# A change to a kernel

A Trainium2 kernel in Tile. Each change is traced through the code before it is run; then its result is given, and at the end why.

## The reference

~~~python
import numpy as np
import jax
import jax.numpy as jnp
def _softmax(x, axis=-1):
    return jax.nn.softmax(x, axis=axis)
def _gelu(x):
    return jax.nn.gelu(x, approximate=True)
def _silu(x):
    return jax.nn.silu(x)
def _sigmoid(x):
    return jax.nn.sigmoid(x)
def _layernorm(x, axis=-1, eps=1e-5):
    m = jnp.mean(x, axis=axis, keepdims=True)
    v = jnp.var(x, axis=axis, keepdims=True)
    return (x - m) / jnp.sqrt(v + eps)
def _scatter_add(tgt, idx, src, axis=0):
    return tgt.at[idx].add(src)
def _segment_sum(src, seg, n):
    return jax.ops.segment_sum(src, seg, n)
kernel_name = 'mk_adj_preln_d1_adj_1024_03d2e8'
def setup_inputs(seed: int = 0):
    np.random.seed(seed)
    _w = jnp.asarray
    def _rec_inputs():
        import jax
        import jax.numpy as jnp
        _gk = jax.random.key(seed)
        x = 7.22e-05 + 1 * jax.random.normal(jax.random.fold_in(_gk, 1), (3327, 1024), jnp.float32)
        _a = jax.random.bernoulli(jax.random.fold_in(_gk, 2), 0.00240457, (3327, 3327))
        _a = jnp.logical_or(_a, jnp.swapaxes(_a, -1, -2))
        _a = jnp.logical_or(_a, jnp.eye(3327, dtype=bool))
        adj = _a.astype(jnp.int32)
        return x, adj
    x, adj = _rec_inputs()
    def _L0_gnn_setup():
        import jax, jax.numpy as jnp
        import numpy as np
        N, D, O = (8192, 1024, 1024)
        key = jax.random.key(seed)
        ks = jax.random.split(key, 6)
        s = 1.0 / np.sqrt(D)
        x = jax.random.normal(ks[0], (N, D), dtype=jnp.float32)
        adj = jax.random.randint(ks[1], (N, N), 0, 2, dtype=jnp.int32)
        Wf = jax.random.normal(ks[2], (D, D), dtype=jnp.float32) * s
        Wg = jax.random.normal(ks[3], (D, D), dtype=jnp.float32) * s
        W = jax.random.normal(ks[4], (D, O), dtype=jnp.float32) * s
        bf = jnp.zeros((D,), dtype=jnp.float32)
        bg = jnp.zeros((D,), dtype=jnp.float32)
        bW = jnp.zeros((O,), dtype=jnp.float32)
        return {'x': x, 'adj': adj, 'Wf': Wf, 'bf': bf, 'Wg': Wg, 'bg': bg, 'W': W, 'bW': bW}
    _L0_gnn_all = _L0_gnn_setup()
    _L0_gnn_in = {k: v for k, v in _L0_gnn_all.items() if k in ('Wf', 'bf', 'Wg', 'bg', 'W', 'bW', )}
    del _L0_gnn_all
    return {
        "x": x,
        "adj": adj,
        "L0_gnn_Wf": _L0_gnn_in["Wf"],
        "L0_gnn_bf": _L0_gnn_in["bf"],
        "L0_gnn_Wg": _L0_gnn_in["Wg"],
        "L0_gnn_bg": _L0_gnn_in["bg"],
        "L0_gnn_W": _L0_gnn_in["W"],
        "L0_gnn_bW": _L0_gnn_in["bW"],
    }
def reference(x, adj, L0_gnn_Wf, L0_gnn_bf, L0_gnn_Wg, L0_gnn_bg, L0_gnn_W, L0_gnn_bW):
    import jax
    import jax.numpy as jnp
    def _L0_gnn_ref(x, adj, Wf, bf, Wg, bg, W, bW):
        import jax, jax.numpy as jnp
        import numpy as np
        N, D, O = (8192, 1024, 1024)
        NEG = jnp.float32(-9000000000000000.0)
        f = x @ Wf + bf
        g = x @ Wg + bg
        e = jax.nn.relu(f @ g.T)
        scores = jnp.where(adj > 0, e, NEG)
        attention = jax.nn.softmax(scores, axis=1)
        x_W = x @ W + bW
        return attention @ x_W
    h = jnp.maximum(_layernorm(x, axis=-1), 0.0)
    x = x + _L0_gnn_ref(h, adj, L0_gnn_Wf, L0_gnn_bf, L0_gnn_Wg, L0_gnn_bg, L0_gnn_W, L0_gnn_bW)
    return x
~~~

## The kernel

This version passes the check below.

~~~python
from contextlib import ExitStack
import concourse.bass as bass
import concourse.tile as tile
from concourse import mybir
from concourse.masks import make_identity
from concourse._compat import with_exitstack
FP = mybir.dt.float32
I32 = mybir.dt.int32
AF = mybir.ActivationFunctionType
ALU = mybir.AluOpType
AX = mybir.AxisListType
PSUM = bass.MemoryType.PSUM
DRAM = bass.MemoryType.DRAM
NEG = -9000000000000000.0
BIG = 3.0e38
EPS = 1e-5
@with_exitstack
def kernel_body(
    ctx: ExitStack,
    tc: tile.TileContext,
    x: bass.AP,
    adj: bass.AP,
    Wf: bass.AP,
    bf: bass.AP,
    Wg: bass.AP,
    bg: bass.AP,
    W: bass.AP,
    bW: bass.AP,
    out: bass.AP,
):
    nc = tc.nc
    N, D = x.shape
    O = W.shape[1]
    P = 128
    CB = 512
    KD = D // P
    NT = (N + P - 1) // P
    NB = (N + CB - 1) // CB
    TPB = CB // P
    OH = O // CB
    R = 2
    def rows(t):
        return min(P, N - t * P)
    def cols(b):
        return min(CB, N - b * CB)
    const = ctx.enter_context(tc.tile_pool(name="const", bufs=1))
    big = ctx.enter_context(tc.tile_pool(name="big", bufs=1))
    dram = ctx.enter_context(tc.tile_pool(name="dram", bufs=1, space=DRAM))
    ident = const.tile([P, P], FP, name="ident")
    make_identity(nc, ident)
    eps = const.tile([P, 1], FP, name="eps")
    nc.gpsimd.memset(eps, EPS)
    bf_sb = const.tile([P, KD], FP, name="bf_sb")
    bg_sb = const.tile([P, KD], FP, name="bg_sb")
    T = [big.tile([P, KD, cols(b)], FP, name=f"T{b}") for b in range(NB)]
    xw_d = [dram.tile([rows(t), O], FP, name=f"xw_d{t}") for t in range(NT)]
    fT_d = [dram.tile([P, KD, rows(t)], FP, name=f"fT_d{t}") for t in range(NT)]
    with tc.tile_pool(name="weights", bufs=2) as wpool:
        def load_weight(w, name):
            w_sb = wpool.tile([P, KD, w.shape[1]], FP, tag="w", name=name)
            for k in range(KD):
                nc.gpsimd.dma_start(w_sb[:, k, :], w[k * P : (k + 1) * P, :])
            return w_sb
        with tc.tile_pool(name="ln", bufs=3) as ln, tc.tile_pool(name="lnc", bufs=1) as lnc, tc.tile_pool(
            name="p_tr", bufs=3, space=PSUM
        ) as p_tr, tc.tile_pool(name="p_xw", bufs=4, space=PSUM) as p_xw:
            bW_sb = lnc.tile([P, O], FP, name="bW_sb")
            def normed_T(t):
                n = rows(t)
                xt = ln.tile([P, D], FP, name="xt")
                nc.sync.dma_start(xt[:n], x[t * P : t * P + n, :])
                st = ln.tile([P, D // CB, 6], FP, name="st")
                for c in range(D // CB):
                    nc.vector.bn_stats(st[:n, c, :], xt[:n, c * CB : (c + 1) * CB])
                mv = ln.tile([P, 2], FP, name="mv")
                nc.vector.bn_aggr(mv[:n], st[:n])
                rstd = ln.tile([P, 1], FP, name="rstd")
                nc.scalar.activation(rstd[:n], mv[:n, 1:2], AF.Sqrt, bias=eps[:n])
                nc.vector.reciprocal(rstd[:n], rstd[:n])
                nc.vector.tensor_scalar(
                    xt[:n], xt[:n], mv[:n, 0:1], rstd[:n], op0=ALU.subtract, op1=ALU.mult
                )
                b, c0 = t // TPB, (t % TPB) * P
                for k0 in range(0, KD, 4):
                    ps = p_tr.tile([P, 4, P], FP, name="ps_tr")
                    for k in range(4):
                        nc.tensor.transpose(
                            ps[:, k, :n], xt[:n, (k0 + k) * P : (k0 + k + 1) * P], ident[:n, :n]
                        )
                    nc.scalar.activation(T[b][:, k0 : k0 + 4, c0 : c0 + n], ps[:, :, :n], AF.Relu)
            def xw_rows(t):
                n = rows(t)
                b, c0 = t // TPB, (t % TPB) * P
                xw = ln.tile([P, O], FP, name="xw")
                for o in range(OH):
                    ps = p_xw.tile([P, CB], FP, name="ps_xw")
                    for k in range(KD):
                        nc.tensor.matmul(
                            ps[:n],
                            T[b][:, k, c0 : c0 + n],
                            W_sb[:, k, o * CB : (o + 1) * CB],
                            start=(k == 0),
                            stop=(k == KD - 1),
                        )
                    nc.vector.tensor_add(
                        xw[:n, o * CB : (o + 1) * CB], ps[:n], bW_sb[:n, o * CB : (o + 1) * CB]
                    )
                nc.sync.dma_start(xw_d[t], xw[:n])
            W_sb = load_weight(W, "W_sb")
            nc.gpsimd.dma_start(bW_sb, bass.AP(tensor=bW.tensor, offset=bW.offset, ap=[[0, P], [1, O]]))
            nc.gpsimd.dma_start(bf_sb, bf.rearrange("(k p) -> p k", p=P))
            nc.gpsimd.dma_start(bg_sb, bg.rearrange("(k p) -> p k", p=P))
            Wf_sb = load_weight(Wf, "Wf_sb")
            normed_T(0)
            for t in range(NT):
                if t + 1 < NT:
                    normed_T(t + 1)
                xw_rows(t)
        with tc.tile_pool(name="stage", bufs=2) as stage, tc.tile_pool(
            name="p_fg", bufs=8, space=PSUM
        ) as p_fg:
            def project_T(b, w_sb, bias):
                n = cols(b)
                s = stage.tile([P, KD, CB], FP, name="s")
                for d in range(KD):
                    ps = p_fg.tile([P, CB], FP, name="ps_fg")
                    for k in range(KD):
                        nc.tensor.matmul(
                            ps[:, :n],
                            w_sb[:, k, d * P : (d + 1) * P],
                            T[b][:, k, :],
                            start=(k == 0),
                            stop=(k == KD - 1),
                        )
                    nc.scalar.activation(s[:, d, :n], ps[:, :n], AF.Identity, bias=bias[:, d : d + 1])
                return s
            for b in range(NB):
                s = project_T(b, Wf_sb, bf_sb)
                for t in range(b * TPB, min(NT, (b + 1) * TPB)):
                    c0 = (t % TPB) * P
                    nc.sync.dma_start(fT_d[t], s[:, :, c0 : c0 + rows(t)])
            Wg_sb = load_weight(Wg, "Wg_sb")
            for b in range(NB):
                s = project_T(b, Wg_sb, bg_sb)
                nc.vector.tensor_copy(T[b], s[:, :, : cols(b)])
    fpool = ctx.enter_context(tc.tile_pool(name="fT", bufs=2))
    spool = ctx.enter_context(tc.tile_pool(name="scores", bufs=2))
    ptpool = ctx.enter_context(tc.tile_pool(name="PT", bufs=1))
    apool = ctx.enter_context(tc.tile_pool(name="adj", bufs=3))
    mpool = ctx.enter_context(tc.tile_pool(name="limit", bufs=2))
    xwpool = ctx.enter_context(tc.tile_pool(name="xw", bufs=4))
    opool = ctx.enter_context(tc.tile_pool(name="res", bufs=2))
    small = ctx.enter_context(tc.tile_pool(name="small", bufs=4))
    p_s = ctx.enter_context(tc.tile_pool(name="p_s", bufs=2, space=PSUM))
    p_t = ctx.enter_context(tc.tile_pool(name="p_t", bufs=2, space=PSUM))
    p_o = ctx.enter_context(tc.tile_pool(name="p_o", bufs=1, space=PSUM))
    def attention(t):
        n = rows(t)
        fT = fpool.tile([P, KD, P], FP, name="fT")
        nc.sync.dma_start(fT[:, :, :n], fT_d[t])
        S = spool.tile([P, N], FP, name="S")
        mx = small.tile([P, NB], FP, name="mx")
        for b in range(NB):
            w = cols(b)
            a = apool.tile([P, CB], I32, name="a")
            nc.gpsimd.dma_start(a[:n, :w], adj[t * P : t * P + n, b * CB : b * CB + w])
            lim = mpool.tile([P, CB], FP, name="lim")
            nc.vector.tensor_scalar(lim[:n, :w], a[:n, :w], 0.0, BIG, op0=ALU.is_gt, op1=ALU.mult)
            nc.vector.tensor_scalar(lim[:n, :w], lim[:n, :w], NEG, None, op0=ALU.add)
            ps = p_s.tile([P, CB], FP, name="ps_s")
            for k in range(KD):
                nc.tensor.matmul(
                    ps[:n, :w], fT[:, k, :n], T[b][:, k, :], start=(k == 0), stop=(k == KD - 1)
                )
            sb = S[:n, b * CB : b * CB + w]
            nc.vector.scalar_tensor_tensor(sb, ps[:n, :w], 0.0, lim[:n, :w], op0=ALU.max, op1=ALU.min)
            nc.vector.tensor_reduce(mx[:n, b : b + 1], sb, AX.X, ALU.max)
        nmx = small.tile([P, 1], FP, name="nmx")
        nc.vector.tensor_reduce(nmx[:n], mx[:n], AX.X, ALU.max, negate=True)
        rs = small.tile([P, 1], FP, name="rs")
        nc.scalar.activation(S[:n], S[:n], AF.Exp, bias=nmx[:n], accum_out=rs[:n])
        nc.vector.reciprocal(rs[:n], rs[:n])
        return S, rs
    def transpose(t, S, PT):
        n = rows(t)
        c0 = (t % R) * P
        for g, j0 in enumerate(range(0, NT, 4)):
            js = range(j0, min(NT, j0 + 4))
            ps = p_t.tile([P, 4, P], FP, name="ps_t")
            for j in js:
                nc.tensor.transpose(
                    ps[: rows(j), j - j0, :n], S[:n, j * P : j * P + rows(j)], ident[:n, :n]
                )
            full = sum(rows(j) == P for j in js)
            for m, i0, i1 in ((P, 0, full), (rows(js[-1]), full, len(js))):
                if i1 > i0:
                    to, of = PT[:m, j0 + i0 : j0 + i1, c0 : c0 + n], ps[:m, i0:i1, :n]
                    if g % 2:
                        nc.scalar.copy(to, of)
                    else:
                        nc.vector.tensor_copy(to, of)
    def output(ts, PT, rss):
        acc = {
            (t, o): p_o.tile([P, CB], FP, name=f"acc{t % R}_{o}") for t in ts for o in range(OH)
        }
        for j in range(NT):
            m = rows(j)
            xw = xwpool.tile([P, O], FP, name="xw2")
            nc.sync.dma_start(xw[:m], xw_d[j])
            for t in ts:
                n = rows(t)
                c0 = (t % R) * P
                for o in range(OH):
                    nc.tensor.matmul(
                        acc[t, o][:n],
                        PT[:m, j, c0 : c0 + n],
                        xw[:m, o * CB : (o + 1) * CB],
                        start=(j == 0),
                        stop=(j == NT - 1),
                    )
        for t in ts:
            n = rows(t)
            r = opool.tile([P, O], FP, name="r")
            nc.gpsimd.dma_start(r[:n], x[t * P : t * P + n, :])
            for o in range(OH):
                ro = r[:n, o * CB : (o + 1) * CB]
                nc.vector.scalar_tensor_tensor(
                    ro, acc[t, o][:n], rss[t][:n], ro, op0=ALU.mult, op1=ALU.add
                )
            nc.gpsimd.dma_start(out[t * P : t * P + n, :], r[:n])
    S, rss = {}, {}
    PT = None
    for t in range(NT + 1):
        if t < NT:
            S[t], rss[t] = attention(t)
        if t:
            u = t - 1
            if u % R == 0:
                PT = ptpool.tile([P, NT, R * P], FP, name="PT")
            transpose(u, S[u], PT)
            if u % R == R - 1 or u == NT - 1:
                output(range(u - u % R, u + 1), PT, rss)
_INS = [
    "x", "adj", "L0_gnn_Wf", "L0_gnn_bf", "L0_gnn_Wg", "L0_gnn_bg", "L0_gnn_W", "L0_gnn_bW",
]
def kernel(**inputs):
    import numpy as _np
    import concourse.bacc as _bacc
    import concourse.tile as _tile
    from concourse import mybir as _mybir
    from concourse.bass_utils import run_bass_kernel_spmd as _run
    nc = _bacc.Bacc("TRN2", target_bir_lowering=False, num_devices=1)
    arrays, args = {}, []
    for name in _INS:
        a = _np.ascontiguousarray(inputs[name])
        arrays[f"in_{name}_dram"] = a
        args.append(nc.dram_tensor(f"in_{name}_dram", a.shape, _mybir.dt.from_np(a.dtype), kind="ExternalInput").ap())
    x = arrays["in_x_dram"]
    args.append(nc.dram_tensor("out_0_dram", x.shape, _mybir.dt.from_np(x.dtype), kind="ExternalOutput").ap())
    with _tile.TileContext(nc) as tc:
        kernel_body(tc, *args)
    r = _run(nc, [arrays], core_ids=[0])
    return r.results[0]["out_0_dram"]
~~~

## The check

Each version is built for the chip and then run in the instruction-level simulator with its race detector on. The run must end, and the outputs must be finite and agree with the reference within bounds. A version can fail by a data race, a semaphore race, a deadlock, NaN or inf, wrong values, a read of memory that it has not written, or a refusal by the build. The simulator fills memory that was never written with NaN and refuses most reads of bytes that still belong to an earlier tile. Tile gives a tile its slot at its first write; tiles of one tag take their slots in the order in which the code first writes them, while other ready work may be reordered; a deadlock over slots is found when the kernel is built.

## Change 1, to the kernel above

~~~diff
--- before.py
+++ after.py
@@ -2,7 +2,7 @@
 import concourse.bass as bass
 import concourse.tile as tile
 from concourse import mybir
-from concourse.masks import make_identity
+from concourse.masks import make_identity, make_upper_triangular
 from concourse._compat import with_exitstack
 FP = mybir.dt.float32
 I32 = mybir.dt.int32
@@ -14,8 +14,15 @@
 NEG = -9000000000000000.0
 BIG = 3.0e38
 EPS = 1e-5
+BF = mybir.dt.bfloat16
+SEG = 16
+KM = 40
+NBIN = 64
+CAPS = [37, 25, 23, 22, 21, 21, 20, 20, 19, 19, 18, 18, 17, 17, 17, 16, 16, 15, 15, 15, 14, 14, 13, 13, 12, 11]
+ONE_CHUNK = 20
+AHEAD = 3
 @with_exitstack
-def kernel_body(
+def dense_path(
     ctx: ExitStack,
     tc: tile.TileContext,
     x: bass.AP,
@@ -240,6 +247,409 @@
             transpose(u, S[u], PT)
             if u % R == R - 1 or u == NT - 1:
                 output(range(u - u % R, u + 1), PT, rss)
+@with_exitstack
+def edge_path(ctx: ExitStack, tc: tile.TileContext, x, adj, Wf, bf, Wg, bg, W, bW, out, flag):
+    nc = tc.nc
+    N, D = x.shape
+    O = W.shape[1]
+    P = 128
+    CB = 512
+    KD = D // P
+    NT = (N + P - 1) // P
+    OH = O // CB
+    SW = -(-N // SEG)
+    PW = 44
+    def rows(t):
+        return min(P, N - t * P)
+    const = ctx.enter_context(tc.tile_pool(name="const", bufs=1))
+    wts = ctx.enter_context(tc.tile_pool(name="wts", bufs=1))
+    dram = ctx.enter_context(tc.tile_pool(name="dram", bufs=1, space=DRAM))
+    hd = dram.tile([N, D], FP, name="hd")
+    pd = dram.tile([N, PW], I32, name="pd")
+    ident = const.tile([P, P], FP, name="ident")
+    make_identity(nc, ident)
+    eps = const.tile([P, 1], FP, name="eps")
+    nc.gpsimd.memset(eps, EPS)
+    iotak = const.tile([P, KM], FP, name="iotak")
+    nc.gpsimd.iota(iotak, pattern=[[1, KM]], base=0, channel_multiplier=0, allow_small_or_imprecise_dtypes=True)
+    ones3 = const.tile([3, P], BF, name="ones3")
+    nc.gpsimd.memset(ones3, 1.0)
+    sel3 = const.tile([3, 3], FP, name="sel3")
+    make_identity(nc, sel3)
+    bads = const.tile([P, NT + 2], FP, name="bads")
+    nc.gpsimd.memset(bads, 0.0)
+    A_sb = wts.tile([P, KD, D], FP, name="A_sb")
+    u_sb = wts.tile([P, D], FP, name="u_sb")
+    c_sb = wts.tile([P, 1], FP, name="c_sb")
+    v3 = wts.tile([3, D], BF, name="v3")
+    bW3 = wts.tile([3, O], BF, name="bW3")
+    def split3(pool, to, of):
+        n = of.shape[1]
+        rest = pool.tile([3, n], FP, name="rest")
+        nc.vector.tensor_copy(rest, of)
+        part = pool.tile([3, n], BF, name="part")
+        acc = pool.tile([3, n], FP, name="part_acc")
+        for i in range(3):
+            nc.vector.tensor_copy(part, rest)
+            if i == 0:
+                nc.vector.tensor_scalar(acc, part, sel3[:, 0:1], None, op0=ALU.mult)
+            else:
+                nc.vector.scalar_tensor_tensor(acc, part, sel3[:, i : i + 1], acc, op0=ALU.mult, op1=ALU.add)
+            if i < 2:
+                nc.vector.tensor_sub(rest, rest, part)
+        nc.vector.tensor_copy(to, acc)
+    with ExitStack() as part1:
+        pool1 = lambda name, bufs, **kw: part1.enter_context(tc.tile_pool(name=name, bufs=bufs, **kw))
+        c1 = pool1("c1", 1)
+        wrow = pool1("wrow", 2)
+        wT = pool1("wT", 2)
+        ln = pool1("ln", 3)
+        apool = pool1("adj", 2)
+        kpool = pool1("key", 2)
+        cpool = pool1("cand", 2)
+        p_tr = pool1("p_tr", 2, space=PSUM)
+        p_mm = pool1("p_mm", 2, space=PSUM)
+        p_small = pool1("p_small", 2, space=PSUM)
+        iotaj = c1.tile([P, N], FP, name="iotaj")
+        nc.gpsimd.iota(iotaj, pattern=[[1, N]], base=1, channel_multiplier=0, allow_small_or_imprecise_dtypes=True)
+        iotad = c1.tile([P, NBIN], FP, name="iotad")
+        nc.gpsimd.iota(iotad, pattern=[[1, NBIN]], base=0, channel_multiplier=0, allow_small_or_imprecise_dtypes=True)
+        tri = c1.tile([P, P], BF, name="tri")
+        make_upper_triangular(nc, tri, val=1.0, diag=False)
+        onesb = c1.tile([P, P], BF, name="onesb")
+        nc.gpsimd.memset(onesb, 1.0)
+        onesd = c1.tile([P, NBIN], FP, name="onesd")
+        nc.gpsimd.memset(onesd, 1.0)
+        pay = c1.tile([P, NT, PW], I32, name="pay")
+        nc.gpsimd.iota(pay[:, :, KM : KM + 1], pattern=[[P, NT], [0, 1]], base=0, channel_multiplier=1)
+        deg = c1.tile([P, NT], FP, name="deg")
+        cnt = c1.tile([P, NT], FP, name="cnt")
+        rp = c1.tile([P, NT], FP, name="rp")
+        oh = c1.tile([P, NT, NBIN], BF, name="oh")
+        nc.gpsimd.memset(deg, 1.0)
+        nc.gpsimd.memset(cnt, 1.0)
+        nc.gpsimd.memset(rp, 0.0)
+        nc.gpsimd.memset(oh[:, NT - 1, :], 0.0)
+        def normed(t):
+            n = rows(t)
+            xt = ln.tile([P, D], FP, name="xt")
+            nc.sync.dma_start(xt[:n], x[t * P : t * P + n, :])
+            st = ln.tile([P, D // CB, 6], FP, name="st")
+            for c in range(D // CB):
+                nc.vector.bn_stats(st[:n, c, :], xt[:n, c * CB : (c + 1) * CB])
+            mv = ln.tile([P, 2], FP, name="mv")
+            nc.vector.bn_aggr(mv[:n], st[:n])
+            rstd = ln.tile([P, 1], FP, name="rstd")
+            nc.scalar.activation(rstd[:n], mv[:n, 1:2], AF.Sqrt, bias=eps[:n])
+            nc.vector.reciprocal(rstd[:n], rstd[:n])
+            nmr = ln.tile([P, 1], FP, name="nmr")
+            nc.vector.scalar_tensor_tensor(nmr[:n], mv[:n, 0:1], -1.0, rstd[:n], op0=ALU.mult, op1=ALU.mult)
+            nc.scalar.activation(xt[:n], xt[:n], AF.Relu, bias=nmr[:n], scale=rstd[:n])
+            nc.sync.dma_start(hd[t * P : t * P + n, :], xt[:n])
+        cum = {}
+        def edges(t):
+            n = rows(t)
+            a = apool.tile([P, N], I32, name="a")
+            nc.sync.dma_start(a[:n], adj[t * P : t * P + n, :])
+            r = kpool.tile([P, N], FP, name="r")
+            nc.scalar.activation(r[:n], a[:n], AF.Relu, accum_out=deg[:n, t : t + 1])
+            nc.gpsimd.tensor_mul(r[:n], r[:n], iotaj[:n])
+            cand = cpool.tile([P, SEG * 8], FP, name="cand")
+            for s in range(SEG):
+                nc.vector.max(cand[:n, s * 8 : s * 8 + 8], r[:n, s * SW : min(N, (s + 1) * SW)])
+            pos = cpool.tile([P, SEG * 8], BF, name="pos")
+            nc.vector.tensor_scalar(
+                pos[:n], cand[:n], 0.0, None, op0=ALU.is_gt, op1=ALU.add, accum_out=cnt[:n, t : t + 1]
+            )
+            lst = cpool.tile([P, KM], FP, name="lst")
+            for i in range(0, KM, 8):
+                nc.vector.max(lst[:n, i : i + 8], cand[:n])
+                if i + 8 < KM:
+                    nc.vector.match_replace(cand[:n], lst[:n, i : i + 8], cand[:n], 0.0)
+            nc.vector.tensor_scalar(lst[:n], lst[:n], float(N), 1.0, op0=ALU.min, op1=ALU.max)
+            nc.vector.tensor_scalar(pay[:n, t, :KM], lst[:n], -1.0, None, op0=ALU.add)
+            dg = cpool.tile([P, 1], FP, name="dg")
+            nc.vector.tensor_scalar(dg[:n], deg[:n, t : t + 1], float(NBIN - 1), None, op0=ALU.min)
+            nc.vector.tensor_copy(pay[:n, t, KM + 1 : KM + 2], dg[:n])
+            nc.vector.tensor_scalar(oh[:n, t, :], iotad[:n], dg[:n], None, op0=ALU.is_equal)
+            ps = p_small.tile([P, NBIN], FP, name="ps_pre")
+            nc.tensor.matmul(ps, tri, oh[:, t, :], start=True, stop=(t == 0))
+            new = cpool.tile([P, NBIN], BF, name="cum")
+            if t:
+                nc.tensor.matmul(ps, onesb, cum[t - 1], start=False, stop=True)
+                nc.vector.tensor_add(new, cum[t - 1], oh[:, t, :])
+            else:
+                nc.vector.tensor_copy(new, oh[:, t, :])
+            cum[t] = new
+            hit = cpool.tile([P, NBIN], FP, name="hit")
+            nc.vector.scalar_tensor_tensor(
+                hit[:n], ps[:n], 1.0, oh[:n, t, :], op0=ALU.mult, op1=ALU.mult, accum_out=rp[:n, t : t + 1]
+            )
+        def transposed(to, of):
+            for g in range(0, KD, 4):
+                ps = p_tr.tile([P, 4, P], FP, name="ps_tr")
+                for k in range(4):
+                    nc.tensor.transpose(ps[:, k, :], of[:, (g + k) * P : (g + k + 1) * P], ident)
+                nc.scalar.copy(to[:, g : g + 4, :], ps)
+        WgT = c1.tile([P, KD, D], FP, name="WgT")
+        bfT = c1.tile([P, KD], FP, name="bfT")
+        bgT = c1.tile([P, KD], FP, name="bgT")
+        bgr = c1.tile([P, KD, P], FP, name="bgr")
+        nc.gpsimd.dma_start(bfT, bf.rearrange("(k p) -> p k", p=P))
+        nc.gpsimd.dma_start(bgT, bg.rearrange("(k p) -> p k", p=P))
+        nc.vector.tensor_copy(bgr, bgT[:, :, None].to_broadcast([P, KD, P]))
+        def load_Wg(c):
+            wr = wrow.tile([P, D], FP, name="wr")
+            nc.sync.dma_start(wr, Wg[c * P : (c + 1) * P, :])
+            transposed(WgT[:, :, c * P : (c + 1) * P], wr)
+        def make_A(c):
+            wr = wrow.tile([P, D], FP, name="wr")
+            nc.sync.dma_start(wr, Wf[c * P : (c + 1) * P, :])
+            WfT = wT.tile([P, KD, P], FP, name="WfT")
+            transposed(WfT, wr)
+            for o in range(OH):
+                ps = p_mm.tile([P, CB], FP, name="ps_A")
+                for k in range(KD):
+                    nc.tensor.matmul(
+                        ps, WfT[:, k, :], WgT[:, k, o * CB : (o + 1) * CB], start=(k == 0), stop=(k == KD - 1)
+                    )
+                nc.scalar.copy(A_sb[:, c, o * CB : (o + 1) * CB], ps)
+            ps = p_small.tile([P, P], FP, name="ps_u")
+            for k in range(KD):
+                nc.tensor.matmul(ps, bgr[:, k, :], WfT[:, k, :], start=(k == 0), stop=(k == KD - 1))
+            nc.scalar.copy(u_sb[:, c * P : (c + 1) * P], ps)
+        def make_rows():
+            bf3 = c1.tile([P, KD, 3], FP, name="bf3")
+            nc.vector.tensor_copy(bf3, bfT[:, :, None].to_broadcast([P, KD, 3]))
+            bWf = c1.tile([3, O], FP, name="bWf")
+            nc.gpsimd.dma_start(bWf, bass.AP(tensor=bW.tensor, offset=bW.offset, ap=[[0, 3], [1, O]]))
+            for o in range(OH):
+                ps = p_mm.tile([P, CB], FP, name="ps_A")
+                for k in range(KD):
+                    nc.tensor.matmul(
+                        ps[:3], bf3[:, k, :], WgT[:, k, o * CB : (o + 1) * CB], start=(k == 0), stop=(k == KD - 1)
+                    )
+                split3(c1, v3[:, o * CB : (o + 1) * CB], ps[:3])
+                split3(c1, bW3[:, o * CB : (o + 1) * CB], bWf[:, o * CB : (o + 1) * CB])
+            ps = p_small.tile([P, P], FP, name="ps_u")
+            for k in range(KD):
+                nc.tensor.matmul(ps[:, 0:1], bgr[:, k, :], bfT[:, k : k + 1], start=(k == 0), stop=(k == KD - 1))
+            nc.scalar.copy(c_sb, ps[:, 0:1])
+        for t in range(NT):
+            edges(t)
+            normed(t)
+            if t < KD:
+                load_Wg(t)
+            elif t < 2 * KD:
+                make_A(t - KD)
+            elif t == 2 * KD:
+                make_rows()
+        ps = p_small.tile([P, NBIN], FP, name="ps_pre")
+        nc.tensor.matmul(ps, onesb, cum[NT - 1], start=True, stop=True)
+        incl = c1.tile([P, NBIN], FP, name="incl")
+        nc.vector.tensor_tensor_scan(incl, onesd, ps, 0.0, op0=ALU.mult, op1=ALU.add)
+        nc.vector.tensor_scalar(incl, incl, -1.0, float(N), op0=ALU.mult, op1=ALU.add)
+        above = kpool.tile([P, N], FP, name="r")[:, : NT * NBIN].rearrange("p (t d) -> p t d", d=NBIN)
+        nc.vector.tensor_mul(above, oh, incl[:, None, :].to_broadcast([P, NT, NBIN]))
+        rank = c1.tile([P, NT], FP, name="rank")
+        nc.vector.tensor_reduce(rank, above, AX.X, ALU.add)
+        ranki = c1.tile([P, NT], I32, name="ranki")
+        nc.vector.tensor_add(ranki, rank, rp)
+        for t in range(NT):
+            n = rows(t)
+            ins = nc.gpsimd.indirect_dma_start(
+                out=pd[:, :],
+                out_offset=bass.IndirectOffsetOnAxis(ap=ranki[:n, t : t + 1], axis=0),
+                in_=pay[:n, t, :],
+                in_offset=None,
+            )
+            tc.declare_no_dep(ins.ins, group="ranked", reason="other rows")
+            tc.add_to_no_dep_group("ranked", ins.ins)
+        ne = c1.tile([P, NT], FP, name="ne")
+        nc.vector.tensor_tensor(ne, deg, cnt, op=ALU.not_equal)
+        nc.vector.tensor_reduce(bads[:, NT : NT + 1], ne, AX.X, ALU.max)
+        nc.vector.tensor_scalar(ne, deg, 1.0, None, op0=ALU.is_lt)
+        nc.vector.tensor_reduce(bads[:, NT + 1 : NT + 2], ne, AX.X, ALU.max)
+    W_sb = ctx.enter_context(tc.tile_pool(name="W", bufs=1)).tile([P, KD, O], FP, name="W_sb")
+    nc.sync.dma_start(W_sb, W.rearrange("(k p) o -> p k o", p=P))
+    psp = ctx.enter_context(tc.tile_pool(name="ps", bufs=3))
+    gpool = ctx.enter_context(tc.tile_pool(name="G", bufs=23))
+    hpool = ctx.enter_context(tc.tile_pool(name="hp", bufs=2))
+    hTpool = ctx.enter_context(tc.tile_pool(name="hT", bufs=1))
+    ypool = ctx.enter_context(tc.tile_pool(name="y", bufs=2))
+    yTpool = ctx.enter_context(tc.tile_pool(name="yT", bufs=1))
+    xpool = ctx.enter_context(tc.tile_pool(name="xp", bufs=2))
+    jpool = ctx.enter_context(tc.tile_pool(name="junk", bufs=1))
+    small = ctx.enter_context(tc.tile_pool(name="small", bufs=3))
+    p_q = ctx.enter_context(tc.tile_pool(name="p_q", bufs=2, space=PSUM))
+    p_t = ctx.enter_context(tc.tile_pool(name="p_t", bufs=2, space=PSUM))
+    p_o = ctx.enter_context(tc.tile_pool(name="p_o", bufs=2, space=PSUM))
+    def gather(to, table, idx):
+        nc.gpsimd.indirect_dma_start(
+            out=to,
+            out_offset=None,
+            in_=table,
+            in_offset=bass.IndirectOffsetOnAxis(ap=idx, axis=0),
+        )
+    def transposed2(to, of, n):
+        for g in range(0, KD, 4):
+            ps = p_t.tile([P, 4, P], FP, name="ps_t")
+            for k in range(4):
+                nc.tensor.transpose(ps[:, k, :n], of[:n, (g + k) * P : (g + k + 1) * P], ident[:n, :n])
+            nc.scalar.copy(to[:, g : g + 4, :n], ps[:, :, :n])
+    def times(pool, name, lT, w_sb, b3, n):
+        halves = []
+        for o in range(OH):
+            ps = pool.tile([P, CB], FP, name=f"{name}{o if pool is p_q else ''}")
+            for k in range(KD):
+                nc.tensor.matmul(ps[:n], lT[:, k, :n], w_sb[:, k, o * CB : (o + 1) * CB], start=(k == 0), stop=False)
+            nc.tensor.matmul(ps[:n], ones3[:, :n], b3[:, o * CB : (o + 1) * CB], start=False, stop=True)
+            halves.append(ps)
+        return halves
+    st = {}
+    def prepare(s):
+        n = rows(s)
+        e = st[s] = {"n": n}
+        pi = e["pi"] = psp.tile([P, PW], I32, name="pi")
+        nc.sync.dma_start(pi[:n], pd[s * P : s * P + n, :])
+        hp = hpool.tile([P, D], FP, name="hp")
+        gather(hp[:n], hd[:, :], pi[:n, KM : KM + 1])
+        hT = hTpool.tile([P, KD, P], FP, name="hT")
+        transposed2(hT, hp, n)
+        q = p_q.tile([P, D], FP, name="q")
+        for o in range(OH):
+            qo = q[:n, o * CB : (o + 1) * CB]
+            for k in range(KD):
+                nc.tensor.matmul(qo, hT[:, k, :n], A_sb[:, k, o * CB : (o + 1) * CB], start=(k == 0), stop=False)
+            nc.tensor.matmul(qo, ones3[:, :n], v3[:, o * CB : (o + 1) * CB], start=False, stop=True)
+        e["q"] = q
+        df = small.tile([P, 1], FP, name="df")
+        nc.vector.tensor_copy(df[:n], pi[:n, KM + 1 : KM + 2])
+        nc.vector.tensor_scalar(bads[:n, s : s + 1], df[:n], float(CAPS[s]), None, op0=ALU.is_gt)
+        mask = e["mask"] = small.tile([P, KM], FP, name="mask")
+        nc.vector.tensor_scalar(mask[:n], iotak[:n], df[:n], NEG, op0=ALU.is_ge, op1=ALU.mult)
+        junk = jpool.tile([P, D], BF, name="junk")
+        ci = e["ci"] = small.tile([P, 1], FP, name="ci")
+        nc.vector.tensor_tensor_reduce(
+            junk[:n], hp[:n], u_sb[:n], 1.0, c_sb[:n], op0=ALU.mult, op1=ALU.add, accum_out=ci[:n]
+        )
+        e["sc"] = small.tile([P, KM], FP, name="sc")
+    G = {}
+    def dot(s, k):
+        e = st[s]
+        n = e["n"]
+        g = G[s, k] = gpool.tile([P, D], FP, name="G")
+        gather(g[:n], hd[:, :], e["pi"][:n, k : k + 1])
+        junk = jpool.tile([P, D], BF, name="junk")
+        nc.vector.tensor_tensor_reduce(
+            junk[:n], g[:n], e["q"][:n], 1.0, e["ci"][:n], op0=ALU.mult, op1=ALU.add,
+            accum_out=e["sc"][:n, k : k + 1],
+        )
+    def softmax(s, k0, k1, last):
+        e = st[s]
+        n = e["n"]
+        sc = e["sc"][:n, k0:k1]
+        nc.vector.scalar_tensor_tensor(sc, sc, 0.0, e["mask"][:n, k0:k1], op0=ALU.max, op1=ALU.add)
+        nm = small.tile([P, 1], FP, name="nm")
+        nc.vector.tensor_reduce(nm[:n], sc, AX.X, ALU.max, negate=True)
+        if k0:
+            nc.vector.tensor_tensor(nm[:n], nm[:n], e["nm"][:n], op=ALU.min)
+        l = small.tile([P, 1], FP, name="l")
+        nc.scalar.activation(sc, sc, AF.Exp, bias=nm[:n], accum_out=l[:n])
+        if k0:
+            al = small.tile([P, 1], FP, name="al")
+            nc.scalar.activation(al[:n], e["nm"][:n], AF.Exp, bias=nm[:n], scale=-1.0)
+            nc.vector.scalar_tensor_tensor(l[:n], e["l"][:n], al[:n], l[:n], op0=ALU.mult, op1=ALU.add)
+            nc.scalar.activation(e["y"][:n], e["y"][:n], AF.Copy, scale=al[:n])
+        e["nm"], e["l"] = nm, l
+        if last:
+            rs = e["rs"] = small.tile([P, 1], FP, name="rs")
+            nc.vector.reciprocal(rs[:n], l[:n])
+            if not k0:
+                nc.vector.tensor_scalar(sc, sc, rs[:n], None, op0=ALU.mult)
+    def combine(s, k0, k1, last):
+        e = st[s]
+        n = e["n"]
+        if not k0:
+            e["y"] = ypool.tile([P, D], FP, name="y")
+        y = e["y"][:n]
+        for k in range(k0, k1):
+            p = e["sc"][:n, k : k + 1]
+            if k == 0:
+                nc.scalar.activation(y, G[s, k][:n], AF.Copy, scale=p)
+            else:
+                nc.vector.scalar_tensor_tensor(y, G[s, k][:n], p, y, op0=ALU.mult, op1=ALU.add)
+        if last and k0:
+            nc.scalar.activation(y, y, AF.Copy, scale=e["rs"][:n])
+    def project(s):
+        e = st[s]
+        n = e["n"]
+        e["xp"] = xpool.tile([P, D], FP, name="xp")
+        gather(e["xp"][:n], x[:, :], e["pi"][:n, KM : KM + 1])
+        yT = yTpool.tile([P, KD, P], FP, name="yT")
+        transposed2(yT, e["y"], n)
+        e["o"] = []
+        for o in range(OH):
+            ps = p_o.tile([P, CB], FP, name="ps_o")
+            for k in range(KD):
+                nc.tensor.matmul(ps[:n], yT[:, k, :n], W_sb[:, k, o * CB : (o + 1) * CB], start=(k == 0), stop=False)
+            nc.tensor.matmul(ps[:n], ones3[:, :n], bW3[:, o * CB : (o + 1) * CB], start=False, stop=True)
+            e["o"].append(ps)
+    def finish(s):
+        e = st[s]
+        n = e["n"]
+        for o in range(OH):
+            xo = e["xp"][:n, o * CB : (o + 1) * CB]
+            nc.vector.tensor_add(xo, e["o"][o][:n], xo)
+        ins = nc.gpsimd.indirect_dma_start(
+            out=out[:, :],
+            out_offset=bass.IndirectOffsetOnAxis(ap=e["pi"][:n, KM : KM + 1], axis=0),
+            in_=e["xp"][:n],
+            in_offset=None,
+        )
+        tc.declare_no_dep(ins.ins, group="results", reason="other rows")
+        tc.add_to_no_dep_group("results", ins.ins)
+    units = []
+    for s, cap in enumerate(CAPS):
+        half = (cap + 1) // 2
+        units += [(s, 0, half), (s, half, cap)] if cap > ONE_CHUNK else [(s, 0, cap)]
+    done = set()
+    def dots(s, ks):
+        for k in ks:
+            if (s, k) not in done:
+                done.add((s, k))
+                dot(s, k)
+    prepare(0)
+    for i, (s, k0, k1) in enumerate(units):
+        if not k0 and s + 1 < NT:
+            prepare(s + 1)
+        last = k1 == CAPS[s]
+        dots(s, range(k0, k1))
+        if not k0 and s:
+            finish(s - 1)
+        softmax(s, k0, k1, last)
+        if i + 1 < len(units):
+            s2, a, b = units[i + 1]
+            dots(s2, range(a, min(b, a + AHEAD)))
+        combine(s, k0, k1, last)
+        if last:
+            project(s)
+    finish(NT - 1)
+    bad = small.tile([P, 1], FP, name="bad")
+    nc.vector.tensor_reduce(bad, bads, AX.X, ALU.max)
+    onesf = small.tile([P, P], FP, name="onesf")
+    nc.vector.memset(onesf, 1.0)
+    ps = p_o.tile([P, CB], FP, name="ps_o")
+    nc.tensor.matmul(ps[0:1, 0:1], bad, onesf[:, 0:1], start=True, stop=True)
+    nc.vector.tensor_copy(flag[0:1, 0:1], ps[0:1, 0:1])
+def kernel_body(tc: tile.TileContext, x, adj, Wf, bf, Wg, bg, W, bW, out):
+    nc = tc.nc
+    with tc.tile_pool(name="flag", bufs=1) as fpool:
+        flag = fpool.tile([1, 1], I32, name="flag")
+        edge_path(tc, x, adj, Wf, bf, Wg, bg, W, bW, out, flag)
+        bad = nc.values_load(flag[0:1, 0:1], min_val=0, max_val=1 << 20)
+        with tc.If(bad > 0):
+            dense_path(tc, x, adj, Wf, bf, Wg, bg, W, bW, out)
 _INS = [
     "x", "adj", "L0_gnn_Wf", "L0_gnn_bf", "L0_gnn_Wg", "L0_gnn_bg", "L0_gnn_W", "L0_gnn_bW",
 ]
~~~

### Trace

1. Hunks, in order.
- Import: adds `make_upper_triangular`.
- Constants: `BF`, `SEG`=16, `KM`=40, `NBIN`=64, `CAPS` (26 entries), `ONE_CHUNK`, `AHEAD`; the old body is renamed `dense_path`.
- `edge_path`, first part: SBUF pools `const`, `wts`, `c1`, `wrow`, `wT`, `ln`, `adj`, `key`, `cand`; DRAM tiles `hd`, `pd`; PSUM pools `p_tr`, `p_mm`, `p_small`, each with two bufs; scatter of `pay` into `pd` by `ranki`.
- `edge_path`, second part: `W_sb`, pools `ps`, `G` (23 bufs), `hp`, `hT`, `y`, `yT`, `xp`, `junk`, `small`; PSUM `p_q`, `p_t`, `p_o`; gathers from `hd` and `x`, scatter into `out`, `flag`.
- New `kernel_body`: runs `edge_path`, then `dense_path` under `tc.If(bad > 0)`.

2. Sizes. N=3327, NT=26, which matches the 26 entries of `CAPS`. `rows(25)`=127. SW=208, and the last segment is 3120:3327, 207 wide. `above` takes 26×64=1664 columns of a 3327-wide tile.

3. PSUM banks. First part: `ps_tr` is 2 KiB, two banks; `ps_A` two; `p_small` has the tags `ps_pre` and `ps_u`, two each. That is 8. Second part: `q` is 4 KiB, so two bufs take 4 banks; `ps_t` 2; `ps_o` 2. Again 8, the count per partition in the Trainium skill, "PSUM — Partial Sum Buffer". Each `qo` is 512 fp32 columns, one bank per group. Both parts fit exactly.

4. SBUF, first part, bytes per partition. `const` about 1100; `wts` 32768+4096+32+2048+2048=40992. `c1`: `iotaj` 13312, `iotad` 256, `tri` 256, `onesb` 256, `onesd` 256, `pay` 4576, `deg`/`cnt`/`rp` 384, `oh` 3328, `WgT` 32768, `bfT`/`bgT` 64, `bgr` 4096, `bf3` 96, `bWf` 4096, `rest` 2048, `part` 1024, `part_acc` 2048, the rest about 640: 69504. `wrow` 8192, `wT` 8192, `ln` about 12900, `adj` 26624, `key` 26624, `cand` about 2700. Total about 196,800, some 192 KiB against about 208 KiB usable. It fits.

5. SBUF, second part. `flag` 32. `const`: 512+32+160+256+32+128=1120. `wts` 40992. `W_sb` 32768. `ps` 3×192=576. `G` 23×4096=94208. `hp` 8192, `hT` 4096, `y` 8192, `yT` 4096, `xp` 8192, `junk` 2048. `small`, 3 bufs: `mask` and `sc` 160 each, `onesf` 512, seven one-column tags at 32: 3×1056=3168. Total 207,680 against about 212,800. About 5,100 bytes remain, so space is not the fault.

6. Slots of `G`. Tile 0 splits into (0,0,19) and (0,19,37). `dots` writes 19 tiles, then `AHEAD` adds k=19..21, so 22 are live before `combine(0,0,19)` frees any. For tile 6, cap 20 is one unit: 20+3=23, exactly `bufs=23`. For tile 25: 11. No slot waits on a later reader.

7. Other slots. `prepare(0)` and `prepare(1)` take both `q` slots. `prepare(2)` comes at unit (1,0,13), after every `dot(0,k)` has read `q` of tile 0. `pi` of tile 0 is last read in `finish(0)`, at that same unit; tiles 0, 1, 2 take three slots, and `prepare(3)` follows later. `mask` and `sc` follow the same pattern with three bufs; `sc` of tile s+1 is first written by the ahead dots. The two `ps_o` of `project(s)` are read by `finish(s)` before `project(s+1)`. `cum[t-1]` and `new` need two slots and have two. No cycle is found here.

8. Accumulation of `ps_pre`: `tri` with `start=True`, then `onesb` with `start=False`, same bank and columns, one group. `oh[:, t, :]` is read on 128 partitions; for t=25 the line `nc.gpsimd.memset(oh[:, NT - 1, :], 0.0)` covers partition 127. `cum` counts at most 26 per lane, exact in bf16.

9. Who writes `pay`? Its shape is `[P, NT, PW]` with PW=44. The writers are three:
- `nc.gpsimd.iota(pay[:, :, KM : KM + 1], ...)`: column 40.
- `nc.vector.tensor_scalar(pay[:n, t, :KM], lst[:n], -1.0, ...)`: columns 0..39.
- `nc.vector.tensor_copy(pay[:n, t, KM + 1 : KM + 2], dg[:n])`: column 41.
None of the memsets covers `pay`. Columns 42 and 43 have no writer under that name.

10. Who reads them? The scatter has `in_=pay[:n, t, :]`, all 44 columns. At t=0 it reads bytes 168..175 of partitions 0..127 of the tile; at t=13 bytes 13×176+168=2456 onward; at t=25 bytes 4568..4575 of 127 partitions. Each trip reads SBUF bytes that the kernel has not written. `pi[:n]` then loads the same two columns from `pd`. Later reads of `pi` are `k < 37`, 40 and 41, so the filler reaches no arithmetic and no output, and the tile is int32, which makes NaN an unlikely label. The read itself remains, on every schedule. `c1` is an early allocation, so the bytes are most likely never written rather than stale; how the simulator treats a DMA source with such bytes is not printed.

11. Ranks. `incl` becomes N minus the inclusive count, the number of rows of higher degree; `rp` is the number of earlier rows of equal degree, if `tri` with `diag=False` is strict. The body of `make_upper_triangular` is not printed. Either strict orientation gives a distinct order within a tile, so `ranki` is a permutation of 0..3326, and the rows declared independent in group "ranked" are disjoint. Partition 127 at t=25 is not scattered.

12. Arithmetic. A=Wf·Wgᵀ, `v3` sums to bf·Wgᵀ, `u_sb` is Wf·bg, `c_sb` is bf·bg; the score is h_i·A·h_j plus these. Unused list entries clamp to index 0 and `mask` adds NEG for k ≥ degree. An all-masked second chunk keeps the earlier maximum through `op=ALU.min` on the negated values. A segment with more than 8 edges gives `deg` ≠ `cnt`, sets `flag`, and `dense_path` overwrites `out`. The values follow the reference.

13. New operands. `tensor_tensor_reduce` takes one PSUM tensor, `q`; GpSimd touches only SBUF and DRAM. `pos` and `junk` are bf16 outputs beside fp32 `accum_out` tiles, and `cum` is a bf16 add. The builder's low-precision check is not printed, so a refusal is possible but not shown. `values_load`, and `dense_path` inside `tc.If`, rest on unprinted code as well.

14. Weighing. Space, banks, slots and values close. A build refusal would come first but rests on unseen checks. The read of `pay` columns 42 and 43 in step 10 follows from printed lines and occurs on every schedule, at the first scatter. It ranks first, with the doubt that the simulator may let unused int32 filler pass through a DMA, in which case the version would pass. The forecast is a read of unwritten memory.

Verdict before the run: it reads memory that it has not written, or goes out of bounds (chance of passing: 33 in 100).

### Result

The version read memory that it had not written, or went out of bounds.

~~~text
RuntimeError: Attempt to read data for sbuf tensor pay_135 (id: 23) accessed memory that's partially uninitialized
~~~

## Trying a fix

Steps 9 and 10 found this: `pay_135` is the tile `pay`, whose columns 42 and 43 the scatter's `in_=pay[:n, t, :]` reads unwritten. The line `PW = 44` set it off. A row must hold only the 42 written columns; narrowing it mends `pay`, `pd` and `pi` together.

~~~diff
--- before.py
+++ after.py
@@ -259,5 +259,5 @@
     OH = O // CB
     SW = -(-N // SEG)
-    PW = 44
+    PW = KM + 2
     def rows(t):
         return min(P, N - t * P)
~~~

Each scattered row is now columns 0..39, 40 and 41, all written on the partitions read; `pi` uses no later column. Tile `pay` shrinks to 26×42×4 = 4368 bytes, so space does not tighten. The risk lies in what the first fault hid: the indirect scatters and gathers, the rank order, a race around the declared groups, and `values_load` with `tc.If`. No further unwritten read shows in the printed lines, so a pass is more likely than not. Chance of passing: 73 in 100.

The patched version passed the check.

The run confirms that the two columns without a writer were the whole of what the check objected to; the patched version was not run on a chip. The patch cures the fault for the check by taking the unwritten bytes out of the transfer, and adds no order. It gives up only the two filler columns, which nothing used. The same width constant serves all three buffers, so no other place is left to mend.

## Why change 1 failed

The deciding rule comes from the check, and the run bears it out: a DMA's read of SBUF memory that the kernel has not written fails, even where the bytes are only moved and no later line uses them. Before the change nothing was at risk here, since the original kernel has no `pay` and no scatter.

On a chip. Only the checker objects to this; by the code and the pages no harm to the result on a chip follows (not run).

The trace in hindsight. Steps 9 and 10 decided it, and both hold.

The first result settles the doubt of steps 10 and 14: the simulator does not let int32 filler pass through a DMA source. The pass of the patched version shows that the build accepts the operands of step 13, and that the helper and builder code behind steps 11 and 13 did not fail this check. Whether the branch with `dense_path` was taken in the run is not printed. No second fault showed.

To carry over. When a change packs several fields into one tile and a DMA moves the whole row, add up the columns that the writers cover and compare the sum with the tile's width; padding columns without a writer are still read by the DMA.
